# A change to a kernel

A Trainium2 kernel in raw Bass. Each change is traced through the code before it is run; then its result is given, and at the end why.

## The inputs

From the reference program:

~~~python
kernel_name = 'mk_decoder_preln_d1_seqx_r8_d22f24'
~~~

The reference program's inputs, by name, type and shape:

~~~text
x: float32 [16, 128, 256]
ctx_1024: float32 [16, 128, 128]
fside_BxSx2_0: float32 [16, 128, 2]
L0_attn_q_w: float32 [256, 256]
L0_attn_q_b: float32 [256]
L0_attn_k_w: float32 [16, 256]
L0_attn_k_b: float32 [16]
L0_attn_v_w: float32 [16, 256]
L0_attn_v_b: float32 [16]
L0_attn_o_w: float32 [256, 256]
L0_attn_o_b: float32 [256]
L0_xattn_Wq: float32 [256, 256]
L0_xattn_Wkv: float32 [128, 512]
L0_xattn_Wout: float32 [256, 256]
L0_xattn_bout: float32 [256]
L0_ffn_router_w: float32 [16, 256]
L0_ffn_w_gate: float32 [16, 256, 176]
L0_ffn_w_up: float32 [16, 256, 176]
L0_ffn_w_down: float32 [16, 176, 256]
L0_ffn_sh_gate: float32 [256, 704]
L0_ffn_sh_up: float32 [256, 704]
L0_ffn_sh_down: float32 [704, 256]
L0_ffn_sh_gate_w: float32 [256, 1]
~~~

## The kernel

This version passes the check below. Parts that the changes do not touch are left out, as marked.

~~~python
from contextlib import ExitStack
import concourse.bass as bass
from concourse import mybir
F32 = mybir.dt.float32
F32R = mybir.dt.float32r
BF16 = mybir.dt.bfloat16
I32 = mybir.dt.int32
U32 = mybir.dt.uint32
ALU = mybir.AluOpType
ACT = mybir.ActivationFunctionType
AX = mybir.AxisListType
P = 128
NB = 16
D = 256
KC = D // P
UH = 16
HD_A = 16
# ... lines 18 to 22 left out
SLOTS = 4
MROW = 96
# ... lines 25 to 52 left out
def valid(j, c, n):
    return not isinstance(j, int) or 0 <= 4 * j + c < n
# ... lines 55 to 64 left out
def by_pair(row):
    return row.rearrange("p (q d u g) -> p u q g d", q=2, d=HD_A, u=2)
def prepare(nc, io, g, tmp):
    def sb(name, shape, dt=F32):
        return tmp.enter_context(nc.sbuf_tensor(name, shape, dt))
# ... lines 70 to 76 left out
    vb_row = sb("vb_row", [1, HD_A])
    vb_heads = sb("vb_heads", [1, P])
    vb_wide = sb("vb_wide", [P, P])
    one = sb("one", [1, 1])
# ... lines 81 to 86 left out
    x, s1, mid, acc = g["x"], g["s1"], g["mid"], g["acc"]
# ... lines 88 to 90 left out
    wT_done, wT_out, turned, trig_done = (sem(n) for n in ("wT_done", "wT_out", "turned", "trig_done"))
    rows_zero, permuted = sem("rows_zero"), sem("permuted")
    turned_row, vb_out, folded = sem("turned_row"), sem("vb_out"), sem("folded")
    with nc.Block() as block:
# ... lines 95 to 108 left out
        def _(act):
            act.wait_ge(rows_zero, 1)
            act.dma_start(bias_row[:, 0:D], io["q_b"].rearrange("(a n) -> a n", a=1)).then_inc(row_in, 16)
            act.dma_start(bias_row[:, D:D + MROW].rearrange("a (r d) -> a r d", d=HD_A),
                          io["k_b"].rearrange("(a r d) -> a r d", a=1, r=1).broadcast_to([1, MROW // HD_A, HD_A])).then_inc(row_in, 16)
# ... lines 114 to 123 left out
        def _(pool):
# ... lines 125 to 137 left out
            nc.gpsimd.memset(g["zero"][:], 0.0).then_inc(built, 1)
# ... lines 139 to 141 left out
        def _(dve):
            nc.vector.memset(one[:], 1.0).then_inc(consts, 1)
            nc.vector.memset(g["kst"][MROW:MROW + 2].bitcast(F32), 1.0)
# ... lines 145 to 149 left out
            nc.vector.tensor_reduce(g["of_head"][:], ident[:].rearrange("p (r i) -> p i r", i=4), AX.X, ALU.add)
            nc.vector.tensor_reduce(fold[:], ident[:].rearrange("p (r i) -> p i r", i=32), AX.X, ALU.add).then_inc(folded, 1)
            dve.wait_ge(folded, 1)
            nc.vector.tensor_reduce(g["of_pair"][0:MROW], fold[0:MROW].rearrange("p (q i) -> p q i", q=2), AX.X, ALU.add)
            nc.vector.tensor_reduce(g["of_pair"][MROW:P], fold[MROW:P].rearrange("p (i q) -> p q i", q=2), AX.X, ALU.add)
# ... lines 155 to 158 left out
            nc.vector.tensor_copy(vb_heads[:].rearrange("p (h d) -> p h d", d=HD_A),
                                  vb_row[:].unsqueeze(1).broadcast_to([1, P // HD_A, HD_A])).then_inc(turned_row, 1)
# ... lines 161 to 163 left out
            nc.vector.tensor_scalar(av[:, 0, :, :, 1], pos[:], FREQ1, None, ALU.mult).then_inc(turned, 1)
            dve.wait_ge(turned, 2)
            af = ang[:].rearrange("p s b f -> p s (b f)")
            nc.vector.tensor_scalar(af[:, 1, :], af[:, 0, :], 3.141592653589793 / 2, None, ALU.add).then_inc(turned, 1)
            dve.wait_ge(turned, 3)
            nc.vector.tensor_scalar(turns[:], af, 1 / (2 * 3.141592653589793), ROUND, ALU.mult, ALU.add).then_inc(turned, 1)
            dve.wait_ge(turned, 4)
            nc.vector.tensor_scalar(turns[:], turns[:], ROUND, None, ALU.subtract).then_inc(turned, 1)
# ... lines 172 to 174 left out
            nc.vector.scalar_tensor_tensor(a1, tf, -TWO_PI_HI, a1, ALU.mult, ALU.add).then_inc(turned, 1)
            dve.wait_ge(turned, 6)
            nc.vector.scalar_tensor_tensor(a1, tf, -TWO_PI_LO, a1, ALU.mult, ALU.add).then_inc(consts, 1)
# ... lines 178 to 185 left out
                                      g["wkv"][:, P * half:P * half + P].rearrange("p (h f c) -> p h f c", h=UH, f=4)).then_inc(permuted, 1)
            dve.wait_ge(wT_done, 1)
            for k in range(KC):
                for r in range(2):
                    nc.vector.tensor_copy(by_pair(g["wqT"][:, k, :])[:, r],
                                          s1[:, 0, P * (2 * k + r):P * (2 * k + r) + P].rearrange("p (q g d) -> p q g d", q=2, g=4)).then_inc(wT_out, 1)
            dve.wait_ge(wT_done, 2)
            nc.vector.tensor_copy(g["woT"][:].rearrange("p k n -> p (k n)"), s1[:, 1, :]).then_inc(wT_out, 1)
            dve.wait_ge(wT_done, 3)
            small = mid[:, 0:192].rearrange("p (w k n) -> p w k n", w=3, k=KC)
            for r in range(3):
                nc.vector.tensor_copy(g["wkT"][:, :, 32 * r:32 * r + 32].rearrange("p k (q d) -> p k q d", q=2),
                                      small[:, 0, :, 0:HD_A].unsqueeze(2).broadcast_to([P, KC, 2, HD_A])).then_inc(wT_out, 1)
            nc.vector.tensor_copy(g["wvT"][:], small[:, 1, :, 0:HD_A]).then_inc(wT_out, 1)
# ... lines 200 to 206 stand in the diff
            nc.vector.tensor_tensor(g["ob"][:, 0, :], s1[:, 0, 0:D], g["ob"][:, 0, :], ALU.add)
        @block.tensor
        def _(pe):
            pe.wait_ge(built, 2)
            pe.wait_ge(w_in, 96)
            for i in range(2):
                for k in range(KC):
                    for r in range(2):
                        last = nc.tensor.transpose(s1[:, i, P * (2 * k + r):P * (2 * k + r) + P], qo_nat[:, i, r, P * k:P * k + P], ident[:])
                last.then_inc(wT_done, 1)
            for w in range(3):
                for k in range(KC):
                    n = NE + 1 if w == 2 else UH
                    last = nc.tensor.transpose(mid[:, 64 * w + 32 * k:64 * w + 32 * k + n], kvr_nat[0:n, w, P * k:P * k + P], ident[0:n, 0:n])
# ... lines 221 to 224 left out
            for c in range(2):
                nc.tensor.matmul(acc[:, c:c + 1], qb_dh[:, P * c:P * c + P], one[:], start=True, stop=True)
            nc.tensor.matmul(acc[:, 3:4], vb_heads[:], one[:], start=True, stop=True)
            nc.tensor.matmul(acc[0:96, 2:3], bias_row[:, D:D + 96], one[:], start=True, stop=True).then_inc(wT_done, 1)
            pe.wait_ge(vb_out, 1)
            pe.wait_ge(wT_out, 5)
# ... lines 231 to 233 left out
def self_attention(nc, g, tmp):
    def sb(name, shape, dt=F32):
        return tmp.enter_context(nc.sbuf_tensor(name, shape, dt))
    def sem(name):
        g["spent_self"].append(tmp.enter_context(nc.semaphore(name)))
        return g["spent_self"][-1]
    x, s1, s2, mid, acc = g["x"], g["s1"], g["s2"], g["mid"], g["acc"]
    qs = g["qs"]
    gate = sb("a_gate", [P, 2])
    ks = sb("ks", [P, SLOTS, 2, P], F32R)
    of_pair = g["of_pair"]
    v = sb("v", [P, SLOTS, VW])
    stats = sb("stats", [P, SLOTS, 6])
    mv = sb("mv", [P, SLOTS, 2])
    rstd = sb("rstd", [P, SLOTS, 2])
    xn = sb("xn", [P, 2, D])
    xnT = sb("xnT", [P, 2, KC, P])
# ... lines 251 to 257 stand in the diff
    pt = sb("pt", [P, 2, 8, P])
    rc = sb("rc", [P, UH])
    sums = sb("sums", [P, 512])
    o = sb("o", [P, 2, D])
    oT = sb("oT", [P, 2, KC, P])
    stack_in = [sem(f"stack_in{i}") for i in range(SLOTS)]
    mrow_in = [sem(f"mrow_in{i}") for i in range(SLOTS)]
    (init, ln_stats, ln_aggr, eps_done, rstd_done, xn_done, trx_done, xnT_done, proj_done, qkv_out, q_hi, q_split,
     k_hi, ks_done, ob_added, s1_done, max_done, mx_hi, mx_split, mT_done, mT_out, s2_done, exp_done, pv_done, sums_out, tb_done, rc_done,
     o_normed, trO_done, oT_done, out_done, x_added) = (sem("a_" + n) for n in (
        "init", "ln_stats", "ln_aggr", "eps_done", "rstd_done", "xn_done", "trx_done", "xnT_done", "proj_done", "qkv_out",
        "q_hi", "q_split", "k_hi", "ks_done", "ob_added", "s1_done", "max_done", "mx_hi", "mx_split", "mT_done", "mT_out",
        "s2_done", "exp_done", "pv_done", "sums_out", "tb_done", "rc_done", "o_normed", "trO_done", "oT_done", "out_done", "x_added"))
    AHEAD = 4
    LN_AHEAD = 5
    widened, tab_done, tab_out, causal_done = sem("widened"), sem("tab_done"), sem("tab_out"), sem("causal_done")
    trig, wide, rope = g["trig"], g["wide"], g["rope"]
    def tables(c):
        return (2 * (c + AHEAD), 2 * (c + AHEAD) + 1) if -AHEAD <= c < 0 else ()
    def at(j, c):
        return 4 * j + c, c % SLOTS, j + c // SLOTS
    def paired(row):
        return row.rearrange("p (q g) -> p g q", q=2)
    with nc.Block() as block:
        @block.sync
        def _(sp):
            for spent in g["spent"]:
                sp.sem_clear(spent)
            def step(j, c):
                if valid(j, c + 3, NB):
# ... lines 288 to 294 left out
                if valid(j, c + 1, NB):
                    b, s, r = at(j, c + 1)
                    sp.wait_ge(mT_out, b + 1)
                    sp.dma_start(qs[MROW:MROW + 4, s].bitcast(F32), mT[:, s % 2, :].bitcast(F32)).then_inc(mrow_in[s], 16)
            steps(sp, step, -LN_AHEAD, 1, 2, NB)
        @block.gpsimd
        def _(pool):
            nc.gpsimd.memset(v[:], 1.0).then_inc(init, 1)
            def step(j, c):
                def causal(u):
                    if valid(j, c, NB):
                        b, _, _ = at(j, c)
                        pool.wait_ge(exp_done, 2 * b + u + 1)
                        nc.gpsimd.tensor_tensor(gate[:, u:u + 1], g["zero"][:, 0:1], g["zero"][:, 0:1], ALU.add)
                        nc.gpsimd.affine_select(out=pt[:, u], in_=pt[:, u], compare_op=ALU.is_ge, fill=0.0, base=0,
                                                pattern=[[0, 8], [1, P]], channel_multiplier=-1).then_inc(causal_done, 1)
                if valid(j, c + 3, NB):
                    b, s, r = at(j, c + 3)
                    p = s % 2
                    pool.wait_ge(qkv_out, b + 1)
                    if not (isinstance(b, int) and b < 2):
                        _, s_2, r_2 = at(j, c + 1)
                        pool.wait_ge(stack_in[s_2], 16 * STACK_DMAS * (r_2 + 1))
                    nc.gpsimd.tensor_tensor(qhi[:, p].rearrange("p k t -> p (k t)"), qf[:, p].rearrange("p k t -> p (k t)"), g["zero"][:, 0:1].broadcast_to([P, D]), ALU.add).then_inc(q_hi, 1)
                    pool.wait_ge(q_hi, b + 1)
                    nc.gpsimd.tensor_tensor(qlo[:, p], qf[:, p], qhi[:, p].bitcast(F32), ALU.subtract).then_inc(q_split, 1)
# ... lines 321 to 328 stand in the diff
                    b, s, r = at(j, c + LN_AHEAD)
                    pool.wait_ge(ln_aggr, b + 1)
                    nc.gpsimd.tensor_tensor(rstd[:, s, 0:1], mv[:, s, 1:2], g["ln_eps"][:, 0:1], ALU.add).then_inc(eps_done, 1)
                    pool.wait_ge(eps_done, b + 1)
                    nc.gpsimd.tensor_tensor(rstd[:, s, 1:2], rstd[:, s, 0:1], g["ln_pow"][:, 0:1], ALU.pow).then_inc(rstd_done, 1)
                if valid(j, c + AHEAD, NB):
                    b, s, r = at(j, c + AHEAD)
                    pool.wait_ge(xn_done, b + 1)
                    nc.gpsimd.tensor_tensor(x[:, b, :], x[:, b, :], g["ob"][:, 0, :], ALU.add).then_inc(ob_added, 1)
            steps(pool, step, -LN_AHEAD, 1, 2, NB)
        @block.vector
        def _(dve):
            for s in range(SLOTS):
                last = nc.vector.tensor_copy(ks[MROW:P, s], of_pair[MROW:P].unsqueeze(2).broadcast_to([P - MROW, 2, P]))
# ... lines 343 to 349 stand in the diff
                b0, sl0, _ = at(j, c - 1)
                done = done and not (isinstance(b0, int) and b0 < 0)
                def row_max(n):
                    if p1:
                        if n == 0:
                            need(dve, mx_split, b1)
                        dve.wait_ge(s1_done, 4 * b1 + n + 1)
                        nc.vector.tensor_reduce(mx[:, 4 * n:4 * n + 4], s1[:, n % 2, :].rearrange("p (h k) -> p h k", h=4),
                                                AX.X, ALU.max).then_inc(max_done, 1)
                if ahead:
                    dve.wait_ge(rstd_done, b + 1)
                    need(dve, trx_done, b - 1)
                    nc.vector.tensor_scalar(xn[:, s % 2, :], x[:, b, :], mv[:, s, 0:1], rstd[:, s, 1:2],
                                            ALU.subtract, ALU.mult).then_inc(xn_done, 1)
                for n in tables(c):
                    need(dve, tab_done, n - 1)
                    for pair in range(2):
                        src = trig[:, n // 4, 4 * (n % 4):4 * (n % 4) + 4, :].unsqueeze(3).broadcast_to([P, 4, 4, UH])
                        nc.vector.tensor_scalar(wide[:, n % 2, :, 64 * pair:64 * pair + 64].rearrange("p b (f h) -> p b f h", h=UH), src,
                                                -1.0 if (n // 4, pair) == (0, 0) else 1.0, None, ALU.mult).then_inc(widened, 1)
                row_max(0)
                if done:
                    dve.wait_ge(tb_done, b0 + 1)
                    pv = acc[:].rearrange("p (i g w) -> p i g w", i=4, g=4)
                    rcv = rc[:].rearrange("p (i g) -> p i g", i=4)
                    nc.vector.reciprocal(rcv, pv[:, :, :, HD_A]).then_inc(rc_done, 1)
                    dve.wait_ge(rc_done, b0 + 1)
                    nc.vector.tensor_tensor(o[:, sl0 % 2, :].rearrange("p (i g d) -> p i g d", i=4, g=4), pv[:, :, :, 0:HD_A],
                                            rcv.unsqueeze(3).broadcast_to([P, 4, 4, HD_A]), ALU.mult).then_inc(o_normed, 1)
                if moments:
                    if isinstance(bm, int) and bm in (0, 4):
# ... lines 381 to 393 stand in the diff
                if moments:
                    nc.vector.bn_aggr(mv[:, sm, :], stats[:, sm, :]).then_inc(ln_aggr, 1)
                if done:
                    dve.wait_ge(out_done, b0 + 1)
                    dve.wait_ge(ob_added, b0 + 1)
                    nc.vector.tensor_tensor(x[:, b0, :], mid[:, 0:D], x[:, b0, :], ALU.add).then_inc(x_added, 1)
                row_max(3)
                if p1:
                    dve.wait_ge(max_done, 4 * b1 + 4)
                    need(dve, mT_done, b1 - 1)
                    nc.vector.tensor_copy(paired(mxs[:, sl1 % 2, 0:UH]).bitcast(F32R), mx[:].rearrange("p (g q) -> p g q", q=2)).then_inc(mx_hi, 1)
                    dve.wait_ge(mx_hi, b1 + 1)
                    nc.vector.tensor_tensor(paired(mxs[:, sl1 % 2, UH:2 * UH]), mx[:].rearrange("p (g q) -> p g q", q=2), paired(mxs[:, sl1 % 2, 0:UH]), ALU.subtract).then_inc(mx_split, 1)
            steps(dve, step, -LN_AHEAD, 1, 2, NB)
        @block.scalar
        def _(act):
            def step(j, c):
                def exps(u):
                    if valid(j, c, NB):
# ... lines 413 to 415 left out
                        nc.scalar.activation(pt[:, u].rearrange("p h q -> p (h q)"), s2[:, u].rearrange("p a n -> p (a n)"),
                                             ACT.Exp, scale=HD_A ** -0.5).then_inc(exp_done, 1)
                exps(0)
                if valid(j, c - 1, NB):
                    b, s, _ = at(j, c - 1)
                    act.wait_ge(trO_done, b + 1)
                    nc.scalar.copy(oT[:, s % 2].rearrange("p k t -> p (k t)"), mid[:, 0:D]).then_inc(oT_done, 1)
                if valid(j, c + 1, NB):
# ... lines 424 to 428 left out
                    nc.scalar.copy(mT[:, s % 2, :], acc[0:32, 384:512]).then_inc(mT_out, 1)
                exps(1)
                if valid(j, c + AHEAD, NB):
                    b, s, _ = at(j, c + AHEAD)
                    p = s % 2
                    act.wait_ge(trx_done, b + 1)
                    nc.scalar.copy(xnT[:, p].rearrange("p k t -> p (k t)"), s2[:, 1, 0, 0:D]).then_inc(xnT_done, 1)
                if valid(j, c, NB):
                    b, s, _ = at(j, c)
                    act.wait_ge(pv_done, 2 * b + 2)
                    need(act, tb_done, b)
                    nc.scalar.copy(sums[:], acc[:]).then_inc(sums_out, 1)
                if valid(j, c + AHEAD, NB):
                    b, s, _ = at(j, c + AHEAD)
                    p = s % 2
                    act.wait_ge(proj_done, b + 1)
                    need(act, q_split, b - 1)
                    need(act, ks_done, b - 1)
                    if isinstance(b, int) and b == 0:
# ... lines 448 to 454 stand in the diff
                    nc.scalar.copy(rope[:, n // 4, 4 * (n % 4):4 * (n % 4) + 4, :].rearrange("p b t -> p (b t)"),
                                   s2[:, n % 2, 0, :]).then_inc(tab_out, 1)
            steps(act, step, -LN_AHEAD, 1, 2, NB)
        @block.tensor
        def _(pe):
            def step(j, c):
                b1, sl1, r1 = at(j, c + 2)
                b2, sl2, r2 = at(j, c)
                b0, sl0, _ = at(j, c - 1)
                b3, sl3, _ = at(j, c + AHEAD)
                ahead, p1, pm, p2, done = (valid(j, c + d, NB) for d in (AHEAD, 2, 1, 0, -1))
                def scores(n):
                    if not p1:
                        return
                    if n == 0:
                        pe.wait_ge(stack_in[sl1], 16 * STACK_DMAS * (r1 + 1))
                        pe.wait_ge(ks_done, b1 + 1)
                    need(pe, max_done, 4 * b1 + n - 1)
                    nc.tensor.matmul(s1[:, n % 2, :], g["identb"][:], g["mask_q"][:], start=True, stop=False)
                    for pair in range(2):
                        last = nc.tensor.matmul(s1[:, n % 2, 2 * P * pair:2 * P * pair + 2 * P], qs[0:MROW, sl1, 2 * n + pair, :], ks[0:MROW, sl1],
                                                start=False, stop=(pair == 1))
                    last.then_inc(s1_done, 1)
                def shifted(u):
# ... lines 479 to 485 left out
                    for q in range(2):
                        last = nc.tensor.matmul(s2[:, u, q, :], ks[:, sl2, q, :], qs[:, sl2, 4 * u:4 * u + 4, :],
                                                start=True, stop=True)
                    last.then_inc(s2_done, 1)
                def values(u):
# ... lines 491 to 497 left out
                    for strip in range(4):
                        last = nc.tensor.matmul(acc[VW * strip:VW * strip + VW, 2 * P * u:2 * P * u + 2 * P], v[:, sl2, :], by_strip[:, strip],
                                                start=True, stop=True)
                    last.then_inc(pv_done, 1)
                def turn_x():
                    if ahead:
                        pe.wait_ge(xn_done, b3 + 1)
                        if p2:
                            pe.wait_ge(exp_done, 2 * b2 + 2)
                        elif isinstance(j, int):
                            need(pe, tab_out, 2 * (c + AHEAD))
# ... lines 509 to 511 left out
                    for n in tables(c):
                        pe.wait_ge(widened, 2 * n + 2)
                        if n % 2:
                            pe.wait_ge(xnT_done, b3 + 1)
# ... lines 516 to 519 left out
                def project():
                    if ahead:
                        pe.wait_ge(xnT_done, b3 + 1)
                        need(pe, qkv_out, b3)
                        need(pe, x_added, b3 - AHEAD)
                        for m in range(2):
                            for k in range(KC):
                                nc.tensor.matmul(mid[:, P * m:P * m + P], g["wqT"][:, k, P * m:P * m + P], xnT[:, sl3 % 2, k, :],
                                                 start=(k == 0), stop=(k == KC - 1))
                        for k in range(KC):
                            nc.tensor.matmul(mid[0:96, 256:384], g["wkT"][:, k, :], xnT[:, sl3 % 2, k, :], start=(k == 0), stop=(k == KC - 1))
                        for k in range(KC):
                            last = nc.tensor.matmul(mid[:, 384:400], xnT[:, sl3 % 2, k, :], g["wvT"][:, k, :], start=(k == 0),
# ... lines 533 to 537 left out
                scores(0)
                shifted(0)
                if done:
                    pe.wait_ge(sums_out, b0 + 1)
                    for i in range(4):
                        last = nc.tensor.transpose(acc[:, P * i:P * i + P], sums[:, P * i:P * i + P], g["ident"][:])
                    last.then_inc(tb_done, 1)
                scores(1)
                shifted(1)
                if done:
                    pe.wait_ge(o_normed, b0 + 1)
                    pe.wait_ge(qkv_out, cap(b0 + AHEAD + 1, NB))
                    for k in range(KC):
                        last = nc.tensor.transpose(mid[:, P * k:P * k + P], o[:, sl0 % 2, P * k:P * k + P], g["ident"][:])
                    last.then_inc(trO_done, 1)
                if pm:
                    pe.wait_ge(mx_split, b2 + 2)
                    need(pe, o_normed, b2)
                    if isinstance(b2, int) and b2 <= 0:
                        need(pe, mT_out, b2 + 1)
                    nc.tensor.matmul(acc[:, 384:512], mxs[:, (sl2 + 1) % 2, :], g["nident"][:],
                                     start=True, stop=True).then_inc(mT_done, 1)
                scores(2)
                if done:
                    pe.wait_ge(oT_done, b0 + 1)
# ... lines 563 to 571 stand in the diff
                    project()
            steps(pe, step, -LN_AHEAD, 1, 2, NB)
def cross_attention(nc, io, g, tmp):
    def sb(name, shape, dt=F32):
        return tmp.enter_context(nc.sbuf_tensor(name, shape, dt))
    def sem(name):
        return tmp.enter_context(nc.semaphore(name))
    x, s1, s2, mid, acc = g["x"], g["s1"], g["s2"], g["mid"], g["acc"]
    NUNIT = 2 * NB
    QK = 4 * P
    kst, of_head = g["kst"], g["of_head"]
    qst = sb("b_qst", [MROW, SLOTS, 4, P], F32R)
    q_spread = sb("b_q_spread", [MROW + 2, 2, UH, P], F32R)
    k_spread = sb("b_k_spread", [MROW, 2, UH, P], F32R)
# ... lines 586 to 616 left out
    LN_AHEAD, PROJ_AHEAD, TURN_AHEAD, V_AHEAD = 7, 6, 5, 2
    FIRST, ENTER, LOOPED, LAST = -7, 5, 5, NUNIT + 1
    TERMS = 3
    def at(j, c):
        return 4 * j + c, c % SLOTS, j + c // SLOTS
    def batch(j, c):
        return 2 * j + c // 2, (c // 2) % 2
    def has(j, c):
        return valid(j, c, NUNIT)
    def k_spread_half(eng, ops, j, c, u, done):
# ... lines 627 to 631 left out
        ops.tensor_tensor(k_spread[:, s % 2, 8 * u:8 * u + 8, :].rearrange("p (n i) t -> p n i t", n=2),
                          kst[0:MROW, s, 2 * u:2 * u + 2, :].unsqueeze(2).broadcast_to([MROW, 2, 4, P]),
                          of_head[0:MROW].unsqueeze(1).unsqueeze(3).broadcast_to([MROW, 2, 4, P]), ALU.mult).then_inc(done, 1)
    with nc.Block() as block:
        @block.sync
        def _(sp):
            for spent in g["spent_self"]:
                sp.sem_clear(spent)
            def stack(j, c, dst, w, parts, done):
# ... lines 641 to 644 left out
                for n in range(TERMS):
                    sp.dma_start(dst[32 * n:32 * n + 32, s].bitcast(F32),
                                 parts[n][:, par, w, half, :].bitcast(F32)).then_inc(done[s], 16)
            def step(j, c):
# ... lines 649 to 653 left out
                if has(j, c + 1):
                    b, s, r = at(j, c + 1)
                    sp.wait_ge(mT_out, b + 1)
                    sp.dma_start(q_spread[MROW:MROW + 2, s % 2].bitcast(F32), mT[:, s % 2, :].bitcast(F32)).then_inc(mrow_in[s], 16)
                if c % 2 and has(j, c + LN_AHEAD):
                    b, p = batch(j, c + LN_AHEAD)
# ... lines 660 to 667 left out
        def _(pool):
            nc.gpsimd.memset(v[:], 1.0).then_inc(init, 1)
            def step(j, c):
                if has(j, c + 1):
# ... lines 672 to 674 left out
                    nc.gpsimd.tensor_tensor(q_spread[0:MROW, s % 2, 8:16, :].rearrange("p (n i) t -> p n i t", n=2),
                                            qst[:, s, 2:4, :].unsqueeze(2).broadcast_to([MROW, 2, 4, P]),
                                            of_head[0:MROW].unsqueeze(1).unsqueeze(3).broadcast_to([MROW, 2, 4, P]), ALU.mult).then_inc(q_spread_p, 1)
                k_spread_half(pool, nc.gpsimd, j, c, 0, k_spread_p)
                if c % 2 == 0 and has(j, c + PROJ_AHEAD):
# ... lines 680 to 682 left out
                    nc.gpsimd.tensor_tensor(by_sin[:].rearrange("p (a t) -> p a t", a=4), swapped[:].rearrange("p (a t) -> p a t", a=4),
                                            g["rope"][:, 0, b, :].unsqueeze(1).broadcast_to([P, 4, P]), ALU.mult).then_inc(sin_done, 1)
                if c % 2 and has(j, c + TURN_AHEAD):
                    b, p = batch(j, c + TURN_AHEAD)
                    pool.wait_ge(qk_hi, b + 1)
                    nc.gpsimd.tensor_tensor(qklo[:, p].rearrange("p a b t -> p (a b t)"), by_cos[:],
                                            qkhi[:, p].rearrange("p a b t -> p (a b t)").bitcast(F32), ALU.subtract).then_inc(qk_lo, 1)
                if c % 2 and has(j, c + LN_AHEAD):
                    b, p = batch(j, c + LN_AHEAD)
                    pool.wait_ge(ln_aggr, b + 1)
                    nc.gpsimd.tensor_tensor(rstd[:, p, 0:1], mv[:, p, 1:2], g["ln_eps"][:, 0:1], ALU.add).then_inc(eps_done, 1)
# ... lines 694 to 696 left out
                    nc.gpsimd.tensor_tensor(x[:, b, :], x[:, b, :], g["ob"][:, 1, :], ALU.add).then_inc(ob_added, 1)
            steps(pool, step, FIRST, ENTER, LOOPED, LAST)
        @block.vector
        def _(dve):
            nc.vector.memset(mxs[:], 0.0)
            def step(j, c):
                even = c % 2 == 0
                b1, sl1, _ = at(j, c + 2)
                p1, done = has(j, c + 2), has(j, c - 1)
                def row_max(n):
                    if p1:
# ... lines 708 to 714 left out
                if done:
# ... lines 716 to 719 left out
                    pv = acc[:].rearrange("p (i n) -> p i n", i=4)[:, :, 0:4 * (HD_B + 1)].rearrange("p i (g w) -> p i g w", g=4)
# ... lines 721 to 723 left out
                    nc.vector.tensor_tensor(o[:, par, P * half:P * half + P].rearrange("p (g i d) -> p i g d", i=4, g=4), pv[:, :, :, 0:HD_B],
                                            rcv.unsqueeze(3).broadcast_to([P, 4, 4, HD_B]), ALU.mult).then_inc(o_normed, 1)
                if not even and has(j, c + TURN_AHEAD):
# ... lines 727 to 729 left out
                    nc.vector.tensor_tensor(by_cos[:], by_cos[:], by_sin[:], ALU.add).then_inc(turned, 1)
                ln = not even and has(j, c + LN_AHEAD)
                b, p = batch(j, c + LN_AHEAD) if ln else (0, 0)
# ... lines 733 to 740 left out
                if not even and has(j, c - 3) and has(j, c - 2):
# ... lines 742 to 744 left out
                    nc.vector.tensor_tensor(x[:, b0, :], mid[:, 0:D], x[:, b0, :], ALU.add).then_inc(x_added, 1)
                if p1:
# ... lines 747 to 750 left out
                    nc.vector.tensor_tensor(mxs[:, sl1 % 2, UH:2 * UH], mx[:], mxs[:, sl1 % 2, 0:UH], ALU.subtract).then_inc(mx_split, 1)
                k_spread_half(dve, nc.vector, j, c, 1, k_spread_v)
                if ln:
                    dve.wait_ge(rstd_done, b + 1)
                    need(dve, trx_done, b - 1)
                    nc.vector.tensor_scalar(xn[:, p, :], x[:, b, :], mv[:, p, 0:1], rstd[:, p, 1:2],
                                            ALU.subtract, ALU.mult).then_inc(xn_done, 1)
                if even and has(j, c + PROJ_AHEAD):
# ... lines 759 to 761 left out
                    nc.vector.tensor_tensor(by_cos[:].rearrange("p (a t) -> p a t", a=4), mid[:].rearrange("p (a t) -> p a t", a=4),
                                            g["rope"][:, 1, b, :].unsqueeze(1).broadcast_to([P, 4, P]), ALU.mult).then_inc(qk_out, 1)
            steps(dve, step, FIRST, ENTER, LOOPED, LAST)
        @block.scalar
        def _(act):
            def step(j, c):
                even = c % 2 == 0
                def exps(u):
                    if has(j, c):
# ... lines 771 to 773 left out
                        nc.scalar.activation(pt[:, u].rearrange("p h q -> p (h q)"), s2[:, u].rearrange("p a n -> p (a n)"),
                                             ACT.Exp, scale=HD_B ** -0.5).then_inc(exp_done, 1)
                def spread_queries(heads):
                    if has(j, c + 1):
# ... lines 778 to 781 left out
                        for i in heads:
                            last = nc.scalar.activation(q_spread[0:MROW, s % 2, 0:8].rearrange("p (n i) t -> p n i t", i=4)[:, :, i, :], qst[:, s, 0:2, :],
                                                        ACT.Copy, scale=of_head[0:MROW, i:i + 1])
                        if heads[-1] == 3:
                            last.then_inc(q_spread_a, 1)
                if has(j, c - 1):
# ... lines 788 to 790 left out
                    nc.scalar.copy(sums[:], acc[:]).then_inc(sums_out, 1)
                if even and has(j, c + V_AHEAD):
# ... lines 793 to 796 left out
                    nc.scalar.copy(v[:, p, :, 0:HD_B], mid[:, 0:D].rearrange("p (h d) -> p h d", h=NH_B)).then_inc(v_out, 1)
# ... lines 798 to 800 left out
                if not even and has(j, c - 3) and has(j, c - 2):
                    b, p = batch(j, c - 3)
                    act.wait_ge(trO_done, b + 1)
                    nc.scalar.copy(oT[:, p].rearrange("p k t -> p (k t)"), mid[:, 0:D]).then_inc(oT_done, 1)
# ... lines 805 to 812 left out
                if even and has(j, c + PROJ_AHEAD):
                    b, p = batch(j, c + PROJ_AHEAD)
                    act.wait_ge(trx_done, b + 1)
                    nc.scalar.copy(xcT[:, p].rearrange("p k t -> p (k t)"), mid[:, 0:3 * P]).then_inc(xcT_done, 1)
                if even:
                    spread_queries((0, 1))
                if has(j, c + 1):
# ... lines 820 to 824 left out
                    nc.scalar.copy(mT[:, s % 2, :], acc[0:32, 384:512]).then_inc(mT_out, 1)
                exps(1)
                spread_queries((2, 3) if even else (1, 2, 3))
                if even and has(j, c + PROJ_AHEAD):
# ... lines 829 to 831 left out
                    nc.scalar.copy(swapped[0:64, :], mid[64:P, :])
                    nc.scalar.copy(swapped[64:P, :], mid[0:64, :]).then_inc(qk_swapped, 1)
            steps(act, step, FIRST, ENTER, LOOPED, LAST)
        @block.tensor
        def _(pe):
            def step(j, c):
# ... lines 838 to 840 left out
                p1, p2 = has(j, c + 2), has(j, c)
                half2 = c % 2
                _, vpar = batch(j, c - half2)
                def scores(n):
                    if not p1:
                        return
                    if n == 0:
                        pe.wait_ge(q_in[sl1], 16 * TERMS * (r1 + 1))
                        pe.wait_ge(k_spread_p, b1 + 1)
                    if n == 2:
                        pe.wait_ge(k_spread_v, b1 + 1)
                    need(pe, max_done, 4 * b1 + n - 1)
                    nc.tensor.matmul(s1[:, n % 2, :], qst[:, sl1, n, :], k_spread[:, sl1 % 2, 4 * n:4 * n + 4, :],
                                     start=True, stop=True).then_inc(s1_done, 1)
# ... lines 855 to 867 left out
                def values(u, d):
# ... lines 869 to 879 left out
                    for h in range(8):
                        row, col = VW * (h % 4), P * (2 * u + h // 4)
                        head = UH * half + 4 * (h % 4) + 2 * u + h // 4
                        last = nc.tensor.matmul(acc[row:row + VW, col:col + P], v[:, par, head, :], pt[:, u, h, :],
                                                start=True, stop=True)
                    last.then_inc(pv_done, 1)
                scores(0)
                values(0, -1)
                values(1, -1)
                if not odd and has(j, c + V_AHEAD):
# ... lines 890 to 892 left out
                    nc.tensor.matmul(mid[:, 0:D], xcT[:, p, KC, :], g["wkv"][:, D:2 * D], start=True, stop=True).then_inc(v_done, 1)
                shifted(0)
                scores(1)
                if has(j, c - 1):
                    b0, _, _ = at(j, c - 1)
                    pe.wait_ge(sums_out, b0 + 1)
                    for i in range(4):
                        last = nc.tensor.matmul(acc[:, P * i:P * i + 4 * (HD_B + 1)], sums[:, P * i:P * i + P], g["gather"][:], start=True, stop=True)
                    last.then_inc(tb_done, 1)
                if not odd and has(j, c + PROJ_AHEAD):
# ... lines 903 to 907 left out
                    for k in range(KC):
                        nc.tensor.transpose(mid[:, P * k:P * k + P], xn[:, p, P * k:P * k + P], g["ident"][:])
                    nc.tensor.transpose(mid[:, 2 * P:3 * P], ctx[:, p, :], g["ident"][:]).then_inc(trx_done, 1)
                scores(2)
                if odd and has(j, c - 3) and has(j, c - 2):
# ... lines 913 to 916 left out
                    for k in range(KC):
                        last = nc.tensor.transpose(mid[:, P * k:P * k + P], o[:, p, P * k:P * k + P], g["ident"][:])
                    last.then_inc(trO_done, 1)
                shifted(1)
                if has(j, c + 1):
# ... lines 922 to 925 left out
                    nc.tensor.matmul(acc[:, 384:512], mxs[:, (sl2 + 1) % 2, :], g["nident"][:],
                                     start=True, stop=True).then_inc(mT_done, 1)
                scores(3)
                if odd and has(j, c - 3) and has(j, c - 2):
                    b, p = batch(j, c - 3)
                    pe.wait_ge(oT_done, b + 1)
                    for k in range(KC):
                        last = nc.tensor.matmul(mid[:, 0:D], oT[:, p, k, :], g["wout"][:, k, :], start=(k == 0), stop=(k == KC - 1))
                    last.then_inc(out_done, 1)
                if not odd and has(j, c + PROJ_AHEAD):
                    b, p = batch(j, c + PROJ_AHEAD)
                    pe.wait_ge(xcT_done, b + 1)
                    for half in range(2):
                        for k in range(KC):
                            nc.tensor.matmul(mid[:, P * half:P * half + P], g["wqB"][:, k, half, :], xcT[:, p, k, :], start=(k == 0), stop=(k == KC - 1))
                    for half in range(2):
                        last = nc.tensor.matmul(mid[:, P * (2 + half):P * (3 + half)], g["wkB"][:, half, :], xcT[:, p, KC, :], start=True, stop=True)
                    last.then_inc(qk_done, 1)
            steps(pe, step, FIRST, ENTER, LOOPED, LAST)
def mixture(nc, io, g, out, tmp):
    def sb(name, shape, dt=F32):
        return tmp.enter_context(nc.sbuf_tensor(name, shape, dt))
# ... lines 948 to 1046 left out
    with nc.Block() as block:
# ... lines 1048 to 1084 left out
        def _(pool):
# ... lines 1086 to 1096 left out
            for n in range(NR):
                four = slice(BT * n, BT * n + BT)
                pool.wait_ge(ln_aggr, BT * n + BT)
                nc.gpsimd.tensor_tensor(rstd[:, 0, four], mv[:, four, 1], g["ln_eps"][:, 0:1].broadcast_to([P, BT]), ALU.add).then_inc(eps_done, 1)
                pool.wait_ge(eps_done, n + 1)
                nc.gpsimd.tensor_tensor(rstd[:, 1, four], rstd[:, 0, four], g["ln_pow"][:, 0:1].broadcast_to([P, BT]), ALU.pow).then_inc(rstd_done, 1)
            for q in range(NCH):
                n = rows_of(q)
                pool.wait_ge(w_hi, q + 1)
                nc.gpsimd.tensor_tensor(sgu[:, :, :, 1, P * q:P * q + n].rearrange("p w k n -> p (w k) n"),
                                        raw_gu[:, :, :, P * q:P * q + n].rearrange("p w k n -> p (w k) n"),
                                        sgu[:, :, :, 0, P * q:P * q + n].rearrange("p w k n -> p (w k) n").bitcast(F32), ALU.subtract)
                nc.gpsimd.tensor_tensor(sd[0:n, q, 1, :], raw_d[0:n, q, :], sd[0:n, q, 0, :].bitcast(F32), ALU.subtract).then_inc(w_lo, 1)
            def low_part(u):
# ... lines 1111 to 1113 left out
                nc.gpsimd.tensor_tensor(hlo[0:r, u % 2, :], h[0:r, u % 2, :], hhi[0:r, u % 2, :].bitcast(F32), ALU.subtract).then_inc(h_lo, 1)
# ... lines 1115 to 1118 left out
            def product(u):
# ... lines 1120 to 1122 left out
                nc.gpsimd.tensor_tensor(h[0:r, u % 2, :], h[0:r, u % 2, :], sg[0:r, u % 2, :], ALU.mult).then_inc(h_done, 1)
# ... lines 1124 to 1153 left out
        def _(act):
# ... lines 1155 to 1191 left out
            nc.scalar.activation(comb[:, :, NE], logits_ps[:, 0:NB * (NE + 1)].rearrange("p (b e) -> p b e", b=NB)[:, :, NE],
                                 ACT.Exp, scale=-1.0).then_inc(r_exp, 1)
# ... lines 1194 to 1221 left out
        def _(dve):
            nc.vector.memset(pr[:, :, NE:NE + 4], -1.0).then_inc(r_dve, 1)
            def moments(n):
# ... lines 1225 to 1229 left out
            def normalised(n):
# ... lines 1231 to 1234 left out
                for i in range(BT):
                    b = BT * n + i
                    last = nc.vector.tensor_scalar(xn[:, n % 2, i, :], x[:, b, :], mv[:, b, 0:1], rstd[:, 1, b:b + 1], ALU.subtract, ALU.mult)
                last.then_inc(xn_done, 1)
            def lo_parts(n):
                dve.wait_ge(x_hi, 2 * n + 2)
                dve.wait_ge(x_full, 2 * n + 2)
                nc.vector.tensor_tensor(xlo[n], xf, xhi[n].bitcast(F32), ALU.subtract).then_inc(x_lo, 1)
            moments(0)
            for n in range(NR):
                if n + 1 < NR:
                    moments(n + 1)
# ... lines 1247 to 1262 left out
            wide = lambda a: a.unsqueeze(2).broadcast_to([P, NB, NE])
# ... lines 1264 to 1267 left out
            then(nc.vector.tensor_tensor(lg[:], lps, wide(red[:, 0, :]), ALU.subtract))
            dve.wait_ge(r_exp, 1)
            then(nc.vector.tensor_reduce(red[:, 1, :], pr[:, :, 0:NE], AX.X, ALU.add))
            then(nc.vector.reciprocal(red[:, 1, :], red[:, 1, :]))
            then(nc.vector.tensor_tensor(pr[:, :, 0:NE], pr[:, :, 0:NE], wide(red[:, 1, :]), ALU.mult))
# ... lines 1273 to 1282 left out
            then(nc.vector.tensor_tensor_scan(flat(nth[:]), flat(resets[:]), flat(chosen[:, 0:NB, :]), 0.0, ALU.mult, ALU.add))
            then(nc.vector.tensor_tensor(nth[:], nth[:], chosen[:, 0:NB, :], ALU.mult))
            dve.wait_ge(ranks_done, 1)
            then(nc.vector.tensor_scalar(counts_i[:, 0, :], ranks[:, NB * NE:(NB + 1) * NE], float(P - 1), None, ALU.add))
            then(nc.vector.tensor_scalar(counts_i[:, 1, :], counts_i[:, 0, :], 7, 7, ALU.arith_shift_right, ALU.logical_shift_left))
            then(nc.vector.tensor_copy(padded[:], counts_i[:, 1, :]))
            then(nc.vector.tensor_tensor_scan(ends[:], resets[:, 0, :], padded[:], 0.0, ALU.mult, ALU.add))
            then(nc.vector.tensor_tensor(starts[:], ends[:], padded[:], ALU.subtract))
            then(nc.vector.tensor_tensor(slot[:], ranks[:, 0:NB * NE].rearrange("p (b e) -> p b e", b=NB),
                                         starts[:].unsqueeze(1).broadcast_to([P, NB, NE]), ALU.add))
            for j in range(TOPK):
                then(nc.vector.scalar_tensor_tensor(pick[:], nth[:], float(j + 1), slot[:], ALU.is_equal, ALU.mult))
                then(nc.vector.tensor_reduce(where[:, j, :], pick[:], AX.X, ALU.add))
# ... lines 1296 to 1301 left out
            then(nc.vector.tensor_scalar(red[:, 3, :], comb[:, :, NE], 1.0, None, ALU.add))
            then(nc.vector.reciprocal(red[:, 3, :], red[:, 3, :]))
            def shared_out(t):
                dve.wait_ge(down_done, NCH * (t + 1))
                for i in range(BT):
                    b = BT * t + i
                    last = nc.vector.scalar_tensor_tensor(x[:, b, :], s2[:, i // 2, 1, D * (i % 2):D * (i % 2) + D], red[:, 3, b:b + 1], x[:, b, :],
                                                          ALU.mult, ALU.add)
# ... lines 1310 to 1313 left out
            for grp in range(TOPK * NB // HC):
                need(dve, hot_used, grp - 2)
                for q in range(HC):
                    c = HC * grp + q
                    nc.vector.tensor_scalar(hot_r[:, grp % 3, q, :], iota_b[:], row_of[:, c:c + 1], None, ALU.is_equal)
                    last = nc.vector.tensor_scalar(hot_b[:, grp % 3, q, 0, :], iota_b[:, 0:NBLK], block_of[:, c:c + 1], float(c - TOPK * NB),
                                                   ALU.is_equal, ALU.mult)
                then(last)
                nc.vector.tensor_scalar(hot_b[:, grp % 3, :, 1, :], hot_b[:, grp % 3, :, 0, :], 0.0, lane[:, 0:1], ALU.is_lt, ALU.mult).then_inc(hot_done, 1)
                if grp == OUT_AT:
                    shared_out(0)
            then(nc.vector.tensor_tensor(comb[:, :, 0:NE], pr[:, :, 0:NE], chosen[:, 0:NB, :], ALU.mult))
            then(nc.vector.tensor_reduce(red[:, 2, :], comb[:, :, 0:NE], AX.X, ALU.add))
            then(nc.vector.tensor_scalar(red[:, 2, :], red[:, 2, :], 1e-9, None, ALU.max))
            then(nc.vector.reciprocal(red[:, 2, :], red[:, 2, :]))
            then(nc.vector.tensor_tensor(comb[:, :, 0:NE], comb[:, :, 0:NE], wide(red[:, 2, :]), ALU.mult))
            dve.wait_ge(hot_used, TOPK * NB // HC)
            then(nc.vector.tensor_copy(table[:], table_ps))
            nc.vector.scalar_tensor_tensor(empty[:], table[:, 0:NBLK], 0.0, slot_no[:], ALU.is_equal, ALU.mult)
            then(nc.vector.scalar_tensor_tensor(table[:, NBLK:2 * NBLK], table[:, 0:NBLK], float(P), table[:, NBLK:2 * NBLK], ALU.mult, ALU.add))
            then(nc.vector.scalar_tensor_tensor(dest[:], empty[:], float(TOPK * TOK), table[:, NBLK:2 * NBLK], ALU.add, ALU.add))
            nc.vector.tensor_scalar(token[:], dest[:], TOK - 1, None, ALU.bitwise_and).then_inc(index_ready, 1)
            then(nc.vector.tensor_tensor(passed, slot_no[0:1, :].unsqueeze(2).broadcast_to([1, NBLK, NE]),
                                         ends[0:1, :].unsqueeze(1).broadcast_to([1, NBLK, NE]), ALU.is_ge))
            then(nc.vector.tensor_reduce(expert[:], passed, AX.X, ALU.add))
            nc.vector.tensor_scalar(expert_i[:], expert[:], float(NE - 1), None, ALU.min).then_inc(index_ready, 1)
            shared_out(1)
            for j in range(TOPK):
                then(nc.vector.scalar_tensor_tensor(pick[:], nth[:], float(j + 1), comb[:, :, 0:NE], ALU.is_equal, ALU.mult))
                then(nc.vector.tensor_reduce(share[:, j, :], pick[:], AX.X, ALU.add))
            for i in range(1, NBLK + 2):
                n = i - 1
                if n < NBLK:
                    dve.wait_ge(silu_e, n + 1)
                    need(dve, ht_done, n - 1)
                    nc.vector.tensor_tensor(hb[:, n % 2, 0:FE], s2[:, n % 2, 0, FE:2 * FE], sb_gate[:, n % 2, :], ALU.mult).then_inc(h_e, 1)
# ... lines 1350 to 1354 left out
            for b in range(NB):
# ... lines 1356 to 1358 left out
                for j in range(TOPK):
                    last = nc.vector.scalar_tensor_tensor(x[:, b, :], yb[:, b, D * j:D * j + D], share[:, j, b:b + 1], x[:, b, :], ALU.mult, ALU.add)
# ... lines 1361 to 1366 left out
        def _(pe):
# ... lines 1368 to 1389 left out
            def hidden(u):
# ... lines 1391 to 1396 left out
                for w, ps, done in ((0, s1[0:r, u % 2, :], gate_done), (1, s2[0:r, u % 2, 0, :], up_done)):
# ... lines 1398 to 1404 left out
                    last.then_inc(done, 1)
# ... lines 1406 to 1417 left out
            def rank_sums():
# ... lines 1419 to 1421 left out
                for b in range(NB):
                    last = nc.tensor.matmul(last2[:, 0, NE * (b + 1):NE * (NB + 1)].rearrange("p (b e) -> p b e", e=NE), ones_b[:],
                                            chosen_b[:, b, :].unsqueeze(1).broadcast_to([P, NB - b, NE]), start=False, stop=(b == NB - 1))
# ... lines 1425 to 1490 left out
def build(nc, io, out):
    with ExitStack() as ctx:
        def sb(name, shape, dt=F32):
            return ctx.enter_context(nc.sbuf_tensor(name, shape, dt))
        g = {
            "x": sb("x_sb", [P, NB, D]),
            "ident": sb("ident", [P, P]), "nident": sb("nident", [P, P]), "identb": sb("identb", [P, P], BF16),
            "ln_eps": sb("ln_eps", [P, 4]), "ln_pow": sb("ln_pow", [P, 4]), "zero": sb("zero", [P, 4]),
            "wr": sb("wr", [P, KC, NE + 1]),
            "s1": ctx.enter_context(nc.psum_tensor("s1", [P, 2, 512], F32)),
            "s2": ctx.enter_context(nc.psum_tensor("s2", [P, 2, 2, 512], F32)),
            "spent": [], "spent_self": [],
            "x_in": [ctx.enter_context(nc.semaphore(n)) for n in ("first_x_in", "rest_x_in")],
        }
        last2 = ctx.enter_context(nc.psum_tensor("last2", [P, 2, 512], F32))
        g["last2"], g["mid"], g["acc"] = last2, last2[:, 0, :], last2[:, 1, :]
        with ExitStack() as att:
            def sa(name, shape, dt=F32):
                return att.enter_context(nc.sbuf_tensor(name, shape, dt))
# ... lines 1510 to 1516 stand in the diff
                "kst": sa("kst", [MROW + 2, SLOTS, 4, P], F32R), "of_head": sa("of_head", [P, 4]), "qs": sa("qs", [P, SLOTS, UH // 2, P], F32R),
                "gather": sa("gather", [P, 4 * (HD_B + 1)]), "of_pair": sa("of_pair", [P, 2]),
                "mask_q": sa("mask_q", [P, 4, P], BF16),
            })
            with ExitStack() as tmp:
                prepare(nc, io, g, tmp)
            with ExitStack() as tmp:
                self_attention(nc, g, tmp)
            with ExitStack() as tmp:
                cross_attention(nc, io, g, tmp)
        with ExitStack() as tmp:
            mixture(nc, io, g, out, tmp)
_INS = [("x", "x"), ("ctx", "ctx_1024"), ("pos", "fside_BxSx2_0"), ("q_w", "L0_attn_q_w"), ("q_b", "L0_attn_q_b"),
# ... lines 1530 to 1550 left out
~~~

## The check

Each version is built for the chip and then run in the instruction-level simulator with its race detector on. The run must end, and the outputs must be finite and agree with the reference within bounds. A version can fail by a data race, a semaphore race, a deadlock, NaN or inf, wrong values, a read of memory that it has not written, or a refusal by the build. The simulator fills memory that was never written with NaN and refuses most reads of bytes that still belong to an earlier tile.

## Change 1, to the kernel above

~~~diff
--- before.py
+++ after.py
@@ -200,7 +200,8 @@
             nc.vector.tensor_copy(g["wr"][:], small[:, 2, :, 0:NE + 1]).then_inc(wT_out, 1)
             dve.wait_ge(wT_done, 4)
             nc.vector.tensor_copy(g["qkb"][:, 0:2], acc[:, 0:2]).then_inc(wT_out, 1)
-            nc.vector.tensor_copy(g["qkb"][0:96, 2:3], acc[0:96, 2:3]).then_inc(wT_out, 1)
+            for q in range(2):
+                nc.vector.tensor_scalar(g["qkb"][0:96, 2 + q:3 + q], acc[0:96, 2:3], g["of_pair"][0:96, q:q + 1], None, ALU.mult).then_inc(wT_out, 1)
             nc.vector.tensor_copy(vb_wide[:], acc[:, 3:4].broadcast_to([P, P])).then_inc(vb_out, 1)
             dve.wait_ge(wT_done, 5)
             dve.wait_ge(ob_in, 32)
@@ -251,7 +252,7 @@
     qf = sb("qf", [P, 2, KC, P])
     qhi = sb("qhi", [P, 2, KC, P], F32R)
     qlo = sb("qlo", [P, 2, KC, P], F32R)
-    kf = sb("kf", [96, 2, P])
+    kf = sb("kf", [96, 2, 2, P])
     mx = sb("mx", [P, UH])
     mxs = sb("mxs", [P, 2, P])
     mT = sb("mT", [32, 2, P], F32R)
@@ -321,8 +322,10 @@
                     need(pool, s2_done, 2 * b - 6)
                     if isinstance(b, int) and b == 0:
                         pool.wait_ge(init, 2)
-                    nc.gpsimd.tensor_tensor(ks[0:MROW, s], kf[:, p].unsqueeze(1).broadcast_to([MROW, 2, P]),
-                                            of_pair[0:MROW].unsqueeze(2).broadcast_to([MROW, 2, P]), ALU.mult).then_inc(k_hi, 1)
+                    nc.gpsimd.tensor_tensor(ks[0:MROW, s].rearrange("p q t -> p (q t)"), kf[:, p].rearrange("p q t -> p (q t)"),
+                                            g["zero"][0:MROW, 0:1].broadcast_to([MROW, 2 * P]), ALU.add).then_inc(k_hi, 1)
+                    pool.wait_ge(k_hi, b + 1)
+                    nc.gpsimd.tensor_tensor(ks[0:32, s], kf[0:32, p], ks[0:32, s].bitcast(F32), ALU.subtract).then_inc(ks_done, 1)
                 causal(0)
                 causal(1)
                 if valid(j, c + LN_AHEAD, NB):
@@ -343,7 +346,7 @@
             last.then_inc(init, 1)
             nc.vector.memset(mxs[:], 0.0)
             def step(j, c):
-                moments, ahead, split, p1, done = (valid(j, c + d, NB) for d in (LN_AHEAD, AHEAD, 3, 2, -1))
+                moments, ahead, p1, done = (valid(j, c + d, NB) for d in (LN_AHEAD, AHEAD, 2, -1))
                 bm, sm, _ = at(j, c + LN_AHEAD)
                 b, s, r = at(j, c + AHEAD)
                 b1, sl1, _ = at(j, c + 2)
@@ -381,13 +384,6 @@
                         dve.wait_ge(g["x_in"][bm // 4], (16, 48)[bm // 4])
                     nc.vector.bn_stats(stats[:, sm, :], x[:, bm, :]).then_inc(ln_stats, 1)
                 row_max(1)
-                if split:
-                    b3, s3, _ = at(j, c + 3)
-                    dve.wait_ge(k_hi, b3 + 1)
-                    for q in range(2):
-                        last = nc.vector.scalar_tensor_tensor(ks[32:64, s3, q], kf[32:64, s3 % 2], of_pair[32:64, q:q + 1],
-                                                              ks[32:64, s3, q].bitcast(F32), ALU.mult, ALU.subtract)
-                    last.then_inc(ks_done, 1)
                 if moments:
                     dve.wait_ge(ln_stats, bm + 1)
                 row_max(2)
@@ -448,7 +444,9 @@
                         act.wait_ge(init, 2)
                     for k in range(KC):
                         nc.scalar.activation(qf[:, p, k, :], mid[:, P * k:P * k + P], ACT.Identity, bias=g["qkb"][:, k:k + 1])
-                    nc.scalar.activation(kf[:, p, :], mid[0:96, 256:384], ACT.Identity, bias=g["qkb"][0:96, 2:3])
+                    for q in range(2):
+                        nc.scalar.activation(kf[:, p, q, :], mid[0:96, 256:384], ACT.Identity, bias=g["qkb"][0:96, 2 + q:3 + q],
+                                             scale=of_pair[0:96, q:q + 1])
                     nc.scalar.copy(v[:, s, 0:HD_A], mid[:, 384:400]).then_inc(qkv_out, 1)
                 for n in tables(c):
                     act.wait_ge(tab_done, n + 1)
@@ -563,9 +561,9 @@
                     for k in range(KC):
                         last = nc.tensor.matmul(mid[:, 0:D], oT[:, sl0 % 2, k, :], g["woT"][:, k, :], start=(k == 0), stop=(k == KC - 1))
                     last.then_inc(out_done, 1)
+                scores(3)
                 if c != -2:
                     turn_x()
-                scores(3)
                 values(0)
                 values(1)
                 if c != -2:
@@ -1510,7 +1508,7 @@
             g.update({
                 "ob": sa("ob", [P, 2, D]),
                 "wqT": sa("wqT", [P, KC, D]), "woT": sa("woT", [P, KC, D]), "wkT": sa("wkT", [P, KC, 96]),
-                "wvT": sa("wvT", [P, KC, HD_A]), "qkb": sa("qkb", [P, 3]),
+                "wvT": sa("wvT", [P, KC, HD_A]), "qkb": sa("qkb", [P, 4]),
                 "wqB": sa("wqB", [P, KC, 2, P]), "wkB": sa("wkB", [P, 2, P]), "wkv": sa("wkv", [P, 2 * D]),
                 "wout": sa("wout", [P, KC, D]), "rope": sa("rope", [P, 2, NB, P]),
                 "trig": sa("trig", [P, 2, NB, 4]), "wide": sa("wide", [P, 2, 4, P]),
~~~

### Trace

1. The hunks, in order.
   - `prepare`: `g["qkb"][0:96, 2:3]` becomes two `tensor_scalar` writes of columns 2 and 3, each scaled by `of_pair`. `wT_out` gains one increment.
   - `kf` grows from [96,2,P] to [96,2,2,P].
   - Pool: `ks[0:MROW]` is now `kf + zero`, followed by a wait on `k_hi` and a subtract into `ks[0:32]` that increments `ks_done`.
   - DVE: the `split` block (wait on `k_hi`, write of `ks[32:64]`, increment of `ks_done`) is removed.
   - ACT: two activations fill `kf`, with pointer scale and bias.
   - PE: `scores(3)` moves ahead of `turn_x()`.
   - `qkb` becomes [P,4].

2. `prepare`, bytes read. `of_pair[0:96]` is reduced from `fold`, where `fold[p,i]` is 1 for i = p % 32. Viewed as (q, 16), `of_pair[p,q]` is 1 exactly when (p % 32)//16 == q. Row 5 gives (1,0), row 20 gives (0,1), row 70 (70 % 32 = 6) gives (1,0).
   Is the same-engine read of `of_pair` as a pointer scalar safe? The Trainium skill's VectorE page warns that a following op can read such an operand stale without a semaphore. Here the `of_pair` reduces are followed by instructions that increment `turned` and by `dve.wait_ge(turned, 2)`, 3, 4 and 6. DVE is a strict FIFO, so a completion of a later instruction covers the reduces. Closed by those waits.

3. `prepare`, counts. `wT_out` reaches 4 (wq), 5 (wo), 8 (wk), 9 (wv), 10 (wr), 11 (qkb 0:2), then 12 and 13 instead of 12. The printed waiter is `pe.wait_ge(wT_out, 5)`, which the fifth increment meets as before. PSUM `acc[0:96, 2:3]` is read after `wT_done` 4, whose matmuls include the one into column 2. There is one PSUM tensor input plus an SBUF scalar, and the output is SBUF fp32. Legal. The outputs fit the four columns of `qkb`.

4. ACT. `kf[:, p, q, :]` = Identity(`mid` * `of_pair[:, q]` + `qkb[:, 2+q]`). With `qkb[:, 2+q]` = bias * `of_pair[:, q]`, the result is `of_pair` * (k + bias), the product that the old Pool line formed. Row 5: q=0 gives k + bias, q=1 gives 0. The Trainium skill's ScalarE page allows both scale and bias as per-partition pointer operands. The name `of_pair` is bound in `self_attention`, and its write lies in an earlier block. Both activations precede the copy that increments `qkv_out`, so one FIFO completion covers them.

5. `kf` reuse. ACT writes batch b into slot b % 2 after `need(act, ks_done, b - 1)`. For b=2 it requires `ks_done` 1, which is now the Pool subtract of batch 0, the last reader of slot 0. For b=7 it requires 6, covering batch 5. For b=15 it requires 14, covering batch 13. The single increment per batch is kept, so no count shifts.

6. Pool. The first instruction has [96,256] operands on all sides, all SBUF, and writes F32R. Then `pool.wait_ge(k_hi, b + 1)`: batch 0 gives 1, batch 9 gives 10, batch 15 gives 16, each met by the instruction just issued. The subtract reads `kf[0:32, p]` and `ks[0:32, s]`, both [32,2,128], and writes in place.
   Does it need the wait across Q7 cores? The partitions match and the wait is there in any case.
   The write over slot s follows `need(pool, s2_done, 2 * b - 6)`. For b=4 this is 2, both `shifted` of batch 0. PE scores of that batch precede them on PE. Slot reuse holds for both writes.

7. Values. Formerly the row blocks held hi, lo, hi; now they hold lo, hi, hi. Does this still pair with the query stack? The low part was in 32:64, so a correct three-term product needs qhi there, with qhi and qlo in the other two blocks. With queries hi, hi, lo the sum was hi·hi + hi·lo + lo·hi and becomes hi·lo + hi·hi + lo·hi, the same terms. With qlo in 0:32 it would lose hi·lo and double hi·hi. The self-attention stack lines 288 to 294 are left out, so this is not settled by a printed line. The sign is `kf - hi`, equal to the old `kf*of_pair - hi`.

8. Readers of `ks`. PE waits `ks_done >= b1 + 1` in `scores(0)`. Pool increments it only after its own wait on `k_hi`, so rows 32:96 are complete too. In PE step c, b1 = c+2 and the value c+3 comes from Pool in step c-1. ACT in step c needs c+3 as well. That Pool turn waits for `qkv_out` c+3, which ACT produced in its step c-2, and for `s2_done` 2(c-1), both made two steps earlier. No cycle.

9. Removed DVE wait. Did other DVE accesses lean on `k_hi`? `xn` has `rstd_done` and `trx_done`; `x` has `ob_added` and `out_done`; `mxs` has `mT_done`; `o` has `tb_done`, and the previous turn's `out_done` implies its transposes are over. The read of `mid` has `out_done`, and PE had waited for `qkv_out` before overwriting that bank. The fixed rows `ks[MROW:P]` still increment `init`, for which Pool waits. Each keeps its own guard.

10. `scores(3)` moved. It waits `max_done >= 4*b1 + 2`, that is `row_max(1)`. For c=-1, b1=1, this is 6. DVE reaches it after `rstd_done`, `trx_done` of an earlier batch, `tab_done` up to 6 (all from earlier steps), then `s1_done` 6, issued by `scores(1)`. For c=5, DVE also needs `tb_done` 5, which PE issued before `scores(1)`. Nothing in DVE before `row_max(1)` needs this step's `turn_x`.
    At c=-2, `turn_x` is not called at this place, so that step is unaltered here.

11. Was anything relying on `turn_x` before `s1_done`? The `xn` slot is guarded by `need(dve, trx_done, b - 1)`, and `xnT` by `trx_done`. `scores(3)` writes the bank `s1[:, 1]`; `turn_x` output, as ACT reads it, lies in `s2[:, 1, 0]`, for the tables in `s2[:, n % 2, 0]`. `row_max(2)` may read `s1[:, 0]` meanwhile, a different bank. ACT reaches the `trx_done` wait after `mT_done` and the `s2_done` work, all issued ahead. For table steps, `widened` comes before `row_max(0)` on DVE, so it is available.

12. Space: `kf` adds 1024 bytes per partition and `qkb` 4. The growth is small and the total cannot be formed from the printed lines.

13. Weighing. No race, cycle or illegal operand follows from the printed lines. The riskiest new access is the in-place Pool subtract on `ks[0:32]`, closed by `pool.wait_ge(k_hi, b + 1)` before it and by `ks_done` for PE and ACT. The remaining doubt is the order of the query blocks in the left-out stack lines, where hi, hi, lo keeps the product intact. The forecast is a pass.

Verdict before the run: it passes the check (chance of passing: 86 in 100).

### Result

The version passed the check. It also gave the right result on a Trainium2 chip.

## Why change 1 passed

A near version failed with a data race:

~~~text
RaceCondition: Serialization hazard (Pool instruction with Q7 core 0 reading SBUF partitions 32-47 then Pool instruction with Q7 core 2 reading SBUF partitions 32-47): the earlier instruction is Pool instruction #28 and engine Pool is only synchronized with Pool instructions through #27 when the current instruction issues; two Q7 cores both reading, or both writing, the same 16 SBUF partitions at the same time can corrupt data and hang the Pool engine (seen on trn2 hardware). Make the Pool engine wait for the earlier instruction's completion before it issues the current one.
Earlier instruction:
[cut]
~~~

From that version to this one:

~~~diff
--- before.py
+++ after.py
@@ -326,5 +326,5 @@
                                             g["zero"][0:MROW, 0:1].broadcast_to([MROW, 2 * P]), ALU.add).then_inc(k_hi, 1)
                     pool.wait_ge(k_hi, b + 1)
-                    nc.gpsimd.tensor_tensor(ks[32:64, s], kf[32:64, p], ks[32:64, s].bitcast(F32), ALU.subtract).then_inc(ks_done, 1)
+                    nc.gpsimd.tensor_tensor(ks[0:32, s], kf[0:32, p], ks[0:32, s].bitcast(F32), ALU.subtract).then_inc(ks_done, 1)
                 causal(0)
                 causal(1)
~~~

The place most easily broken is the new Pool subtract, because it covers only 32 partitions and has no Pool wait of its own after it. The line that keeps it right is `nc.gpsimd.tensor_tensor(ks[0:32, s], kf[0:32, p], ks[0:32, s].bitcast(F32), ALU.subtract)`, through its start partition 0. The printed Pool compute instructions of this block all start at 0, so each group of 16 partitions stays with one core.

In the near version the operands start at 32, so core 0 reads partitions 32-47. A following instruction from 0 reads them with core 2, the pair of cores in the message. `pool.wait_ge(k_hi, b + 1)` orders the add before the subtract, not the subtract before a later Pool instruction. Pool does not wait for `ks_done`. Instruction #28 is likely this subtract and #27 the `k_hi` add. The later instruction is likely the `rstd` add on `mv`, since `causal` issues nothing on the first trips. The rule on two cores reading the same 16 partitions comes from the message. The GPSIMD page of the Trainium skill adds that consecutive Pool instructions are no barrier between cores.

Moving the low part to `0:32` needs query blocks that still pair correctly; the correct result confirms that they do.

The trace in hindsight. The forecast was right, but the deciding neighbour was not examined. Step 6 came nearest: it compared the subtract with the add before it ("The partitions match") and never with the next Pool instruction. Step 13 is false where it calls the subtract "closed by `pool.wait_ge(k_hi, b + 1)` before it and by `ks_done` for PE and ACT": the near version has both and races; start partition 0 closes it. The recounted semaphore values in steps 3, 5, 6, 8 and 10 hold. Step 7 rested on the left-out stack lines; the pass settles that the products pair. Step 12 left the space total open; the accepted build settles it.

To carry over. When a Pool instruction on a partition subset is added, compare its start partition with those of both Pool neighbours, and look for a completion wait wherever different cores would touch the same 16 partitions.
